# A change to a kernel

A Trainium2 kernel in raw Bass. Each change is traced through the code before it is run; then its result is given, and at the end why.

## The inputs

From the reference program:

~~~python
kernel_name = 'mk_conv_preact_d1_conv_nhwc256_90a124'
_drawn_inputs = setup_inputs
def setup_inputs(seed: int = 0):
    np.random.seed(seed)
    _w = jnp.asarray
    def _rec_inputs():
        import jax
        import jax.numpy as jnp
        _gk = jax.random.key(seed)
        x = -0.0003929 + 0.9999 * jax.random.normal(jax.random.fold_in(_gk, 1), (16, 64, 64, 256), jnp.float32)
        return x
    x = _rec_inputs()
    def _L0_conv_setup():
        import jax, jax.numpy as jnp
        import numpy as np
        B, H, W, C = (16, 64, 64, 256)
        key = jax.random.key(seed)
        k1, k2, k3 = jax.random.split(key, 3)
        x = jax.random.normal(k1, (B, H, W, C), dtype=jnp.float32)
        W_qkv = jax.random.normal(k2, (C, 3 * C), dtype=jnp.float32) / np.sqrt(C)
        W_out = jax.random.normal(k3, (C, C), dtype=jnp.float32) / np.sqrt(C)
        b_out = jnp.zeros((C,), dtype=jnp.float32)
        return {'x': x, 'W_qkv': W_qkv, 'W_out': W_out, 'b_out': b_out}
    _L0_conv_all = _L0_conv_setup()
    _L0_conv_in = {k: v for k, v in _L0_conv_all.items() if k in ('W_qkv', 'W_out', 'b_out', )}
    del _L0_conv_all
    return {
        "x": x,
        "L0_conv_W_qkv": _L0_conv_in["W_qkv"],
        "L0_conv_W_out": _L0_conv_in["W_out"],
        "L0_conv_b_out": _L0_conv_in["b_out"],
    }
def setup_inputs(seed=0):
    import zlib
    import numpy as np
    out = dict(_drawn_inputs(seed))
    spreads = {'L0_conv_b_out': (0.0, 0.1)}
    factors = {}
    for name, (base, spread) in spreads.items():
        noise = np.random.default_rng([zlib.crc32(name.encode()), seed]).standard_normal(out[name].shape)
        drawn = base * np.exp(spread * noise) if base else spread * noise
        out[name] = jnp.asarray(drawn.astype(out[name].dtype))
    for name, factor in factors.items():
        out[name] = (out[name] * factor).astype(out[name].dtype)
    return out
~~~

## The kernel

This version passes the check below. Parts that the changes do not touch are left out, as marked.

~~~python
from contextlib import ExitStack
import concourse.bass as bass
from concourse import mybir
ALU = mybir.AluOpType
ACT = mybir.ActivationFunctionType
AX_X = mybir.AxisListType.X
F32 = mybir.dt.float32
F32R = mybir.dt.float32r
P = 128
GROUPS = 32
EPS = 1e-5
TILES = 4
CH = TILES * P
NCH = 8
HALF = NCH // 2
# ... lines 16 to 18 left out
E_SLOTS = 4
S_SLOTS = 4
O_SLOTS = 4
def build(nc: bass.Bass, xt: bass.AP, xn: bass.AP, w: bass.AP, b_out: bass.AP, out: bass.AP):
    B, _, _, CB, _ = xt.shape
    C = CB * P
# ... lines 25 to 30 left out
    with ExitStack() as ctx:
        def sb(name, shape, dt=F32):
            return ctx.enter_context(nc.sbuf_tensor(name, shape, dt))
        def psum(name, shape):
            return ctx.enter_context(nc.psum_tensor(name, shape, F32))
        def sem(name):
            return ctx.enter_context(nc.semaphore(name))
        XT = NCH + len(DOUBLED)
        xt_hi = sb("xt_hi", [P, XT, CB, CH], F32R)
        with nc.sbuf_tensor("xt_raw", [P, XT, CB, CH], F32) as xt_raw:
            pass
        xt_lo = sb("xt_lo", [P, XT, CB, CH], F32R)
        with nc.sbuf_tensor("e_raw", [P, NCH, TILES, C], F32) as e_raw:
            pass
        e_lo = sb("e_lo", [P, NCH, TILES, C], F32R)
        e_hi = sb("e_hi", [P, E_SLOTS, TILES, C], F32R)
        x_hi = sb("x_hi", [P, X_SLOTS, TILES, C + 2], F32R)
        with nc.sbuf_tensor("x_raw", [P, X_SLOTS, TILES, C], F32) as x_raw:
            pass
        x_lo = sb("x_lo", [P, X_SLOTS, TILES, C], F32R)
        xs = sb("xs", [P, S_SLOTS, CH])
        with nc.sbuf_tensor("w_setup", [P, 2, CB, C], F32) as w_setup:
            pass
        o_stage = sb("o_stage", [P, O_SLOTS, CH])
        wv_t, wo = w_setup[:, 0], w_setup[:, 1]
        wk = sb("wk", [P, CB, C])
        wk_hi = sb("wk_hi", [P, CB, C], F32R)
        wk_lo = sb("wk_lo", [P, CB, C], F32R)
        wq_t = sb("wq_t", [P, CB, C])
        wq_r = sb("wq_r", [P, CB, C])
        wvo = sb("wvo", [P, CB, C])
        wvo_r = sb("wvo_r", [P, CB, C])
        wq_sum = sb("wq_sum", [P, C])
        b_col = sb("b_col", [P, CB])
        ones = sb("ones", [P, P])
        zero_eye = sb("zero_eye", [P, 3 * P])
        ident = zero_eye[:, P:2 * P]
# ... lines 68 to 75 stand in the diff
        m_hi = sb("m_hi", [P, CB, C], F32R)
        m_lo = sb("m_lo", [P, CB, C], F32R)
        bn = sb("bn", [P, CB, NCH, 6])
        mv = sb("mv", [P, CB, 2])
        dev = sb("dev", [P, CB])
        var2 = sb("var2", [P, CB])
        var_eps = sb("var_eps", [P, CB])
        neg_mean = sb("neg_mean", [P, 2, CB])
        rstd = sb("rstd", [P, 2, CB])
        m_blk = sb("m_blk", [P, 2, CB])
        wait_holder = sb("wait_holder", [P, 1])
        m_all = sb("m_all", [P, CB])
        dm = sb("dm", [P, 2, CB])
        alpha = sb("alpha", [P, 2, CB])
        z0 = sb("z0", [P, CB])
        z = sb("z", [P, CB])
        rz = sb("rz", [P, CB])
        b_mean = sb("b_mean", [P, CB])
        bias = sb("bias", [P, CB])
        ps_k = psum("ps_k", [P, 2, 2, 2 * C])
# ... lines 96 to 101 stand in the diff
        xs_loaded = [sem(f"xs_loaded{s}") for s in range(S_SLOTS)]
        stored = [sem(f"stored{s}") for s in range(O_SLOTS)]
        filled = sem("filled")
        consts_ready = sem("consts_ready")
        setup_ps = sem("setup_ps")
        setup_sb = sem("setup_sb")
        bn_done = sem("bn_done")
        mv_ready = sem("mv_ready")
        mean_ps = sem("mean_ps")
        mean_read = sem("mean_read")
        var2_ready = sem("var2_ready")
        var_ps = sem("var_ps")
        var_eps_ready = sem("var_eps_ready")
        rstd_ready = sem("rstd_ready")
        wk_hi_ready = sem("wk_hi_ready")
        wk_ready = sem("wk_ready")
        wvo_r_ready = sem("wvo_r_ready")
        xt_hi_ready = sem("xt_hi_ready")
        xt_lo_ready = sem("xt_lo_ready")
        x_hi_ready = sem("x_hi_ready")
        x_lo_ready = sem("x_lo_ready")
# ... lines 123 to 133 stand in the diff
        alpha_ready = sem("alpha_ready")
        sub_done = sem("sub_done")
        e_ready = sem("e_ready")
        e_hi_ready = sem("e_hi_ready")
        e_lo_ready = sem("e_lo_ready")
        g_ps = sem("g_ps")
        acc0_ready = sem("acc0_ready")
        z0_ready = sem("z0_ready")
        z_ready = sem("z_ready")
        rz_ready = sem("rz_ready")
        wq_r_ready = sem("wq_r_ready")
# ... lines 145 to 168 left out
        def _(sp):
            def row(ap, n):
                return ap[bass.ds(n, 1)].rearrange("a p n -> (a p) n")
            def load_xt(b, parity, j):
                sp.dma_start(xt_raw[:, slot(j, parity)].rearrange("p c n -> p (c n)"),
                             row(xt_chunks, b * NCH + j)).then_inc(xt_loaded[j], 16)
            def load_x(b, j):
                sp.dma_start(x_raw[:, j % X_SLOTS].rearrange("p t c -> p (t c)"),
                             row(xn_chunks, b * NCH + j)).then_inc(x_loaded[j % X_SLOTS], 16)
            def load_xs(b, q):
                src = xt_halves[bass.ds(b * NCH + q // CB, 1)][:, :, q % CB, :].rearrange("a p n -> (a p) n")
                sp.dma_start(xs[:, q % S_SLOTS, :], src).then_inc(xs_loaded[q % S_SLOTS], 16)
            def store(b, u, h):
                sp.wait_ge(o_ready, b * (CB * NCH) + CB * u + h + 1)
                q = CB * u + h
                sp.dma_start(row(out_halves, b * (NCH * CB) + EMIT_ORDER[u] * CB + h),
# ... lines 185 to 192 stand in the diff
            for j in DOUBLED:
                sp.wait_ge(bn_done, CB * (j + 1))
                sp.wait_ge(xt_hi_ready, j + 1)
                load_xt(1, 1, j)
            for q in range(S_SLOTS):
                load_xs(1, q)
            for q in range(S_SLOTS, CB * NCH):
                sp.wait_ge(bn_done, NCH * CB + q - S_SLOTS + 1)
                load_xs(1, q)
            def period(b, parity, more, more2):
                for j in range(X_SLOTS, NCH):
                    sp.wait_ge(g_ps, b * NCH + (j - X_SLOTS + 1))
                    load_x(b, j)
                if more2:
                    for q in range(S_SLOTS):
                        sp.wait_ge(bn_done, b * (NCH * CB) + 2 * NCH * CB - S_SLOTS + q + 1)
                        load_xs(b + 2, q)
                if more:
                    for j in range(X_SLOTS):
                        sp.wait_ge(g_ps, b * NCH + (j + NCH - X_SLOTS + 1))
                        load_x(b + 1, j)
                for u, j in enumerate(EMIT_ORDER):
                    if more2 or (more and j not in DOUBLED):
                        sp.wait_ge(e_ps, b * (CB * NCH) + CB * u + CB)
# ... lines 217 to 222 left out
                    if more2 and u < 6:
                        for q in range(S_SLOTS + 2 * u, S_SLOTS + 2 * u + 2):
                            sp.wait_ge(bn_done, b * (NCH * CB) + 2 * NCH * CB + q - S_SLOTS + 1)
                            load_xs(b + 2, q)
            images(sp, period)
            for s in stored:
                sp.wait_ge(s, 16 * B * NCH * CB // O_SLOTS)
        @block.gpsimd
        def _(pool):
            nc.gpsimd.memset(ones[:], 1.0).then_inc(consts_ready, 1)
            nc.gpsimd.memset(neg_half[:], -0.5).then_inc(consts_ready, 1)
            nc.gpsimd.memset(x_hi[:].bitcast(F32)[:, :, :, C:C + 2], 1.0).then_inc(consts_ready, 1)
            nc.gpsimd.memset(zero_eye[:], 0.0).then_inc(filled, 1)
            pool.wait_ge(filled, 1)
            nc.gpsimd.affine_select(out=ident, in_=ident, compare_op=ALU.not_equal, fill=1.0, base=0,
                                    pattern=[[-1, P]], channel_multiplier=1).then_inc(consts_ready, 1)
# ... lines 239 to 244 left out
            nc.gpsimd.affine_select(out=g3, in_=g3, compare_op=ALU.is_ge, fill=0.0, base=GC - 1,
                                    pattern=[[GC, P // GC], [0, GC]], channel_multiplier=-1).then_inc(consts_ready, 1)
# ... lines 247 to 250 left out
                s = slot(j, parity)
                nc.gpsimd.tensor_tensor(xt_lo[:, s], xt_raw[:, s], xt_hi[:, s].bitcast(F32),
                                        ALU.subtract).then_inc(xt_lo_ready, 1)
            def x_low(b, j):
                pool.wait_ge(x_hi_ready, b * NCH + (j + 1))
                s = j % X_SLOTS
                nc.gpsimd.tensor_tensor(x_lo[:, s], x_raw[:, s], x_hi[:, s, :, 0:C].bitcast(F32),
                                        ALU.subtract).then_inc(x_lo_ready, 1)
            def rstd_of(b, parity):
                pool.wait_ge(var_eps_ready, b + 1)
                nc.gpsimd.tensor_tensor(rstd[:, parity], var_eps[:], neg_half[:], ALU.pow).then_inc(rstd_ready, 1)
# ... lines 262 to 267 stand in the diff
                x_low(0, j)
            def period(b, parity, more, more2):
                if more:
                    for j in DOUBLED:
                        xt_low(b + 1, 1 - parity, j)
                x_low(b, 4)
                if more:
                    rstd_of(b + 1, 1 - parity)
                for j in range(5, NCH):
                    x_low(b, j)
                if more:
# ... lines 279 to 285 left out
        def _(pe):
            def k_mm(parity, j, t, ws, xs_, c, start, stop):
                return nc.tensor.matmul(ps_k[:, j % 2, t // 2, (t % 2) * C:(t % 2 + 1) * C],
# ... lines 289 to 291 left out
            def keys_high(b, parity, j, t0, t1):
                if t0 == 0:
                    pe.wait_ge(xt_hi_ready, b * NCH + (j + 1))
                    if j == 0:
                        pe.wait_ge(wk_ready, b + 1)
                    if j >= 2:
                        pe.wait_ge(max_done, b * (2 * NCH) + (2 * j - 2))
# ... lines 299 to 304 left out
                for t in range(t0, t1):
                    for c in range(CB):
                        last = k_mm(parity, j, t, 0, 1, c, False, c == CB - 1)
                    if t % 2 == 1:
                        last.then_inc(k_ps, 1)
            def keys(b, parity, j):
                keys_high(b, parity, j, 0, TILES)
                keys_low(b, parity, j, 0, TILES)
            def keys_tiles(b, parity, j, t0, t1):
                for t in range(t0, t1):
                    keys_high(b, parity, j, t, t + 1)
# ... lines 316 to 330 stand in the diff
                pe.wait_ge(mv_ready, b + 1)
                nc.tensor.matmul(ps_k[:, 1, 0, 0:CB], grp[:], mv[:, :, 0], start=True, stop=True).then_inc(mean_ps, 1)
            def stats_var(b):
                pe.wait_ge(var2_ready, b + 1)
                nc.tensor.matmul(ps_k[:, 1, 1, 0:CB], grp[:], var2[:], start=True, stop=True).then_inc(var_ps, 1)
            def gather_high(b, j):
                pe.wait_ge(e_hi_ready, b * NCH + (j + 1))
                if j == 0:
                    pe.wait_ge(sub_done, b * NCH + HALF)
                if j == HALF and not (isinstance(b, int) and b == 0):
                    pe.wait_ge(o_ready, b * (CB * NCH))
                pe.wait_ge(x_lo_ready, b * NCH + (j + 1))
                for t in range(TILES):
                    for d in range(CB):
                        w_ = e_hi[:, j % E_SLOTS, t, d * P:(d + 1) * P]
                        nc.tensor.matmul(ps_g[j // HALF][:, d, 0:C + 2], w_, x_hi[:, j % X_SLOTS, t, :],
                                         start=(j % HALF == 0 and t == 0), stop=False, skip_group_check=True)
                        nc.tensor.matmul(ps_g[j // HALF][:, d, 0:C], w_, x_lo[:, j % X_SLOTS, t, :],
                                         start=False, stop=False, skip_group_check=True)
            def gather_low(b, j):
                pe.wait_ge(e_lo_ready, b * NCH + (j + 1))
                for t in range(TILES):
                    for d in range(CB):
                        last = nc.tensor.matmul(ps_g[j // HALF][:, d, 0:C + 2], e_lo[:, j, t, d * P:(d + 1) * P],
                                                x_hi[:, j % X_SLOTS, t, :], start=False,
                                                stop=(j % HALF == HALF - 1 and t == TILES - 1),
                                                skip_group_check=True)
                last.then_inc(g_ps, 1)
            def gather(b, j):
                gather_high(b, j)
                gather_low(b, j)
            def combine_u(b):
                pe.wait_ge(wq_r_ready, b * CB + CB)
                for c in range(CB):
                    for d in range(CB):
                        if c == 0:
                            pe.wait_ge(acc_ready, b * CB + (d + 1))
                        last = nc.tensor.matmul(ps_g0[:, c, 0:C], acc[:, d, c * P:(c + 1) * P], wq_r[:, d, :],
                                                start=(d == 0), stop=(d == CB - 1))
                    last.then_inc(u_ps, 1)
            def combine_m(b):
                pe.wait_ge(wvo_r_ready, b + 1)
                pe.wait_ge(u_ready, b + 1)
                for i in range(CB):
                    for c in range(CB):
                        last = nc.tensor.matmul(ps_g0[:, i, 0:C], u_sb[:, c, i * P:(i + 1) * P], wvo_r[:, c, :],
                                                start=(c == 0), stop=(c == CB - 1))
                    last.then_inc(m_ps, 1)
            def bias_sum(b, parity):
                pe.wait_ge(m_full_ready, b + 1)
                for h in range(CB):
                    for c in range(CB):
                        last = nc.tensor.matmul(ps_g0[:, 0, h:h + 1], m_full[:, c, h * P:(h + 1) * P],
# ... lines 384 to 386 left out
            def emit_high(b, parity, u, h):
                if u > 0:
                    pe.wait_ge(o_ready, b * (CB * NCH) + (CB * (u - 1) + h + 1))
                elif h == 0:
                    pe.wait_ge(m_hi_ready, b + 1)
                s = slot(EMIT_ORDER[u], parity)
                for n, x_ in enumerate((xt_hi, xt_lo)):
                    for c in range(CB):
                        nc.tensor.matmul(ps_e[:, h, :], m_hi[:, c, h * P:(h + 1) * P], x_[:, s, c, :],
                                         start=(n == 0 and c == 0), stop=False, skip_group_check=True)
            def emit_low(b, parity, u, h):
                if u == 0 and h == 0:
                    pe.wait_ge(m_lo_ready, b + 1)
                s = slot(EMIT_ORDER[u], parity)
                for c in range(CB):
                    last = nc.tensor.matmul(ps_e[:, h, :], m_lo[:, c, h * P:(h + 1) * P], xt_hi[:, s, c, :],
                                            start=False, stop=(c == CB - 1), skip_group_check=True)
                last.then_inc(e_ps, 1)
            def emit(b, parity, u):
                for h in range(CB):
# ... lines 407 to 413 stand in the diff
                                            start=(e == 0), stop=(e == CB - 1))
            last.then_inc(setup_ps, 1)
# ... lines 416 to 424 stand in the diff
                    turn_max(0, 0)
                elif j == 5:
                    spread_max(0, 0)
            def period(b, parity, more, more2):
# ... lines 429 to 445 stand in the diff
                    keys_tiles(n, np_, 0, 0, 4)
                combine_u(b)
                if more:
                    keys_tiles(n, np_, 1, 0, 2)
# ... lines 450 to 460 stand in the diff
                    if more:
                        if u == 5:
                            keys_high(n, np_, 4, 0, TILES)
                            turn_max(n, 0)
                            keys_low(n, np_, 4, 0, TILES)
                            spread_max(n, 0)
                        else:
                            keys(n, np_, u - 1)
                    emit(b, parity, u)
                if more:
                    keys(n, np_, 7)
            images(pe, period)
        @block.scalar
        def _(act):
            def xt_high(b, parity, j):
                act.wait_ge(xt_loaded[j], b * 16 + 16)
                s = slot(j, parity)
                nc.scalar.activation(xt_hi[:, s], xt_raw[:, s], ACT.Copy).then_inc(xt_hi_ready, 1)
            def x_high(b, j):
                act.wait_ge(x_loaded[j % X_SLOTS], b * 32 + 16 * (j // X_SLOTS) + 16)
                s = j % X_SLOTS
                nc.scalar.activation(x_hi[:, s, :, 0:C], x_raw[:, s], ACT.Copy).then_inc(x_hi_ready, 1)
            def keys_out(b, j, h):
                act.wait_ge(k_ps, b * (2 * NCH) + (2 * j + h + 1))
                nc.scalar.activation(e_raw[:, j, 2 * h:2 * h + 2, :].rearrange("p t c -> p (t c)"),
# ... lines 486 to 497 stand in the diff
            def wvo_scaled(b, parity):
                act.wait_ge(rstd_ready, b + 1)
                for c in range(CB):
                    last = nc.scalar.activation(wvo_r[:, c, :], wvo[:, c, :], ACT.Copy,
                                                scale=rstd[:, parity, c:c + 1])
                last.then_inc(wvo_r_ready, 1)
            def wk_high(b, parity):
                act.wait_ge(rstd_ready, b + 1)
                for c in range(CB):
                    last = nc.scalar.activation(wk_hi[:, c, :], wk[:, c, :], ACT.Copy, scale=rstd[:, parity, c:c + 1])
                last.then_inc(wk_hi_ready, 1)
            def wq_scaled(b):
                act.wait_ge(rz_ready, b + 1)
                for d in range(CB):
                    nc.scalar.activation(wq_r[:, d, :], wq_t[:, d, :], ACT.Copy,
                                         scale=rz[:, d:d + 1]).then_inc(wq_r_ready, 1)
            def emit(b, u):
                for h in range(CB):
                    act.wait_ge(e_ps, b * (CB * NCH) + (CB * u + h + 1))
                    if u == 0 and h == 0:
                        act.wait_ge(bias_ready, b + 1)
                    q = CB * u + h
                    if not (isinstance(b, int) and b == 0 and q < O_SLOTS):
                        act.wait_ge(stored[q % O_SLOTS], b * (16 * NCH * CB // O_SLOTS) + 16 * (q // O_SLOTS))
                    nc.scalar.activation(o_stage[:, q % O_SLOTS, :], ps_e[:, h, :], ACT.Identity,
# ... lines 523 to 549 stand in the diff
                keys_out(b, 7, 1)
                if more:
# ... lines 552 to 564 stand in the diff
                    x_high(n, 0)
                    keys_out(n, 0, 1)
                    x_high(n, 1)
                    keys_out(n, 1, 0)
                    x_high(n, 2)
                    keys_out(n, 1, 1)
                    x_high(n, 3)
                emit(b, 0)
                emit(b, 1)
                if more:
                    xt_high(n, np_, 2)
                emit(b, 2)
                if more:
                    xt_high(n, np_, 3)
                    keys_out(n, 2, 0)
                    keys_out(n, 2, 1)
                    xt_high(n, np_, 4)
                emit(b, 3)
                if more:
                    keys_out(n, 3, 0)
                    keys_out(n, 3, 1)
                    xt_high(n, np_, 5)
                emit(b, 4)
                if more:
                    keys_out(n, 4, 0)
# ... lines 590 to 611 stand in the diff
        def _(dve):
            def bn_first(j):
                dve.wait_ge(xt_loaded[j], 16)
                for c in range(CB):
                    nc.vector.bn_stats(bn[:, c, j, :], xt_raw[:, j, c, :]).then_inc(bn_done, 1)
            def bn_half(b, q):
                dve.wait_ge(xs_loaded[q % S_SLOTS], b * (16 * NCH * CB // S_SLOTS) - 16 * NCH * CB // S_SLOTS
                            + 16 * (q // S_SLOTS) + 16)
                if q == 0:
                    dve.wait_ge(mv_ready, b)
                nc.vector.bn_stats(bn[:, q % CB, q // CB, :], xs[:, q % S_SLOTS, :]).then_inc(bn_done, 1)
            def bn_sum(b):
                dve.wait_ge(bn_done, b * (NCH * CB) + NCH * CB)
                nc.vector.memset(wait_holder[:], 0.0)
                for c in range(CB):
                    last = nc.vector.bn_aggr(mv[:, c, :], bn[:, c, :, :].rearrange("p k s -> p (k s)"))
                last.then_inc(mv_ready, 1)
            def mean_of(b, parity):
                dve.wait_ge(mean_ps, b + 1)
                nc.vector.tensor_tensor(dev[:], mv[:, :, 0], ps_k[:, 1, 0, 0:CB], ALU.subtract)
                nc.vector.tensor_scalar(neg_mean[:, parity, :], ps_k[:, 1, 0, 0:CB], -1.0, None,
                                        ALU.mult).then_inc(mean_read, 1)
                dve.wait_ge(mean_read, b + 1)
                for c in range(CB):
                    last = nc.vector.tensor_scalar(var2[:, c:c + 1], dev[:, c:c + 1], dev[:, c:c + 1], mv[:, c, 1:2],
                                                   ALU.mult, ALU.add)
                last.then_inc(var2_ready, 1)
            def var_of(b):
                dve.wait_ge(var_ps, b + 1)
                nc.vector.tensor_scalar(var_eps[:], ps_k[:, 1, 1, 0:CB], EPS, None, ALU.add).then_inc(var_eps_ready, 1)
            def wk_low(b, parity):
                dve.wait_ge(wk_hi_ready, b + 1)
                for c in range(CB):
                    last = nc.vector.scalar_tensor_tensor(out=wk_lo[:, c, :], in0=wk[:, c, :],
                                                          scalar=rstd[:, parity, c:c + 1],
                                                          in1=wk_hi[:, c, :].bitcast(F32),
                                                          op0=ALU.mult, op1=ALU.subtract)
# ... lines 649 to 680 stand in the diff
                for d in range(CB):
                    last = nc.vector.tensor_scalar(dm[:, :, d], m_blk[:, :, d], m_all[:, d:d + 1], None, ALU.subtract)
                last.then_inc(dm_ready, 1)
            def shift(b, j):
                blk = j // HALF
                src = (ps_g0, ps_k[:, 0])[blk]
                if j % HALF == 0:
                    dve.wait_ge(bc_ps, b * 2 + (blk + 1))
                nc.vector.tensor_tensor(e_raw[:, j], e_raw[:, j],
# ... lines 690 to 696 stand in the diff
                dve.wait_ge(g_ps, b * NCH + HALF)
                dve.wait_ge(alpha_ready, b + 1)
                nc.vector.tensor_tensor(z0[:], ps_g0[:, :, C], alpha[:, 0, :], ALU.mult).then_inc(z0_ready, 1)
                for d in range(CB):
                    last = nc.vector.tensor_scalar(acc[:, d, :], ps_g0[:, d, 0:C], alpha[:, 0, d:d + 1], None, ALU.mult)
                last.then_inc(acc0_ready, 1)
            def take_second(b):
                dve.wait_ge(g_ps, b * NCH + NCH)
                dve.wait_ge(z0_ready, b + 1)
                for d in range(CB):
                    last = nc.vector.scalar_tensor_tensor(out=z[:, d:d + 1], in0=ps_e[:, d, C:C + 1],
                                                          scalar=alpha[:, 1, d:d + 1], in1=z0[:, d:d + 1],
                                                          op0=ALU.mult, op1=ALU.add)
# ... lines 710 to 713 left out
                for d in range(CB):
                    nc.vector.scalar_tensor_tensor(out=acc[:, d, :], in0=ps_e[:, d, 0:C], scalar=alpha[:, 1, d:d + 1],
                                                   in1=acc[:, d, :], op0=ALU.mult, op1=ALU.add).then_inc(acc_ready, 1)
# ... lines 717 to 721 left out
            def take_u(b, parity):
                for c in range(CB):
                    dve.wait_ge(u_ps, b * CB + (c + 1))
                    last = nc.vector.scalar_tensor_tensor(out=u_sb[:, c, :], in0=wq_sum[:],
                                                          scalar=neg_mean[:, parity, c:c + 1], in1=ps_g0[:, c, 0:C],
                                                          op0=ALU.mult, op1=ALU.add)
                last.then_inc(u_ready, 1)
            def take_m(b, parity):
                for i in range(CB):
                    dve.wait_ge(m_ps, b * CB + (i + 1))
                    last = nc.vector.scalar_tensor_tensor(out=m_hi[:, i, :], in0=ps_g0[:, i, 0:C],
                                                          scalar=rstd[:, parity, i:i + 1], in1=eye[i],
                                                          op0=ALU.mult, op1=ALU.add)
                last.then_inc(m_hi_ready, 1)
                for i in range(CB):
                    last = nc.vector.scalar_tensor_tensor(out=m_full[:, i, :], in0=ps_g0[:, i, 0:C],
                                                          scalar=rstd[:, parity, i:i + 1], in1=eye[i],
                                                          op0=ALU.mult, op1=ALU.add)
# ... lines 740 to 743 left out
            def bias_of(b):
                dve.wait_ge(bias_ps, b + 1)
                dve.wait_ge(b_mean_ready, b + 1)
                if not (isinstance(b, int) and b == 0):
                    dve.wait_ge(o_ready, b * (CB * NCH))
                nc.vector.tensor_tensor(bias[:], ps_g0[:, 0, 0:CB], b_mean[:], ALU.add).then_inc(bias_ready, 1)
            for j in range(NCH):
                bn_first(j)
            bn_sum(0)
            mean_of(0, 0)
            var_of(0)
            wk_low(0, 0)
            for j in range(HALF):
# ... lines 757 to 772 stand in the diff
            e_low(0, 0)
            shift(0, 2)
            key_maxes(0, 6)
# ... lines 776 to 805 stand in the diff
                take_u(b, parity)
                if more:
# ... lines 808 to 846 stand in the diff
    import concourse.bacc as bacc
    from concourse.bass_utils import run_bass_kernel_spmd
    x = np.asarray(inputs["x"])
    B, H, W, C = x.shape
    CB = C // P
    xt = np.ascontiguousarray(x.reshape(B, NCH, CH, CB, P).transpose(0, 1, 4, 3, 2))
    xn = np.ascontiguousarray(x.reshape(B, NCH, TILES, P, C).transpose(0, 1, 3, 2, 4))
    w_qkv, w_out = np.asarray(inputs["L0_conv_W_qkv"]), np.asarray(inputs["L0_conv_W_out"])
    parts = (w_qkv[:, C:2 * C], w_qkv[:, 0:C].T, w_qkv[:, 2 * C:3 * C].T, w_out)
    w = np.ascontiguousarray(np.stack([a.reshape(CB, P, C).transpose(1, 0, 2) for a in parts], axis=1))
# ... lines 857 to 867 left out
~~~

## The check

Each version is built for the chip and then run in the instruction-level simulator with its race detector on. The run must end, and the outputs must be finite and agree with the reference within bounds. A version can fail by a data race, a semaphore race, a deadlock, NaN or inf, wrong values, a read of memory that it has not written, or a refusal by the build. The simulator fills memory that was never written with NaN and refuses most reads of bytes that still belong to an earlier tile. The race detector takes semaphore waits and drains, with what follows from them, as order. Queue order serves between TensorE's matmuls and transposes, except in the row-tile case below; on another engine it does not order a compute instruction's write after an earlier compute instruction's read, whatever the distance. It also counts as data races, when nothing orders them, two engines on one PSUM bank and 32-partition quadrant, reads included; two matmuls from different row tiles of one tiling mode into one bank and quadrant; and two Pool instructions in which different Q7 cores both read or both write the same 16 partitions, the cores being counted from each operand's start partition. A wait on an engine's compute instruction covers its earlier compute instructions. Most reads of SBUF or PSUM bytes last written under another tensor's name are refused, padding included.

## Change 1, to the kernel above

~~~diff
--- before.py
+++ after.py
@@ -68,8 +68,7 @@
         eye = [zero_eye[:, P:3 * P], zero_eye[:, 0:2 * P]]
         grp = sb("grp", [P, P])
         neg_half = sb("neg_half", [P, CB])
-        mx = sb("mx", [P, TILES * C])
-        diag = sb("diag", [P, CB, P])
+        mx = sb("mx", [P, 2 * C])
         acc = sb("acc", [P, CB, C])
         u_sb = sb("u_sb", [P, CB, C])
         m_full = acc
@@ -96,6 +95,7 @@
         ps_g0 = psum("ps_g0", [P, CB, CH])
         ps_e = psum("ps_e", [P, CB, CH])
         ps_g = (ps_g0, ps_e)
+        wk_loaded = sem("wk_loaded")
         w_loaded = sem("w_loaded")
         xt_loaded = [sem(f"xt_loaded{j}") for j in range(NCH)]
         x_loaded = [sem(f"x_loaded{s}") for s in range(X_SLOTS)]
@@ -123,11 +123,8 @@
         k_ps = sem("k_ps")
         k_out = sem("k_out")
         max_done = sem("max_done")
-        fold_a = sem("fold_a")
-        fold_done = sem("fold_done")
         t_ps = sem("t_ps")
         m_blk_ready = sem("m_blk_ready")
-        diag_ready = sem("diag_ready")
         bc_ps = sem("bc_ps")
         m_all_ready = sem("m_all_ready")
         dm_ready = sem("dm_ready")
@@ -185,8 +182,9 @@
                              o_stage[:, q % O_SLOTS, :]).then_inc(stored[q % O_SLOTS], 16)
             for j in range(NCH):
                 load_xt(0, 0, j)
-            for i, to in enumerate((wk, wq_t, wv_t, wo)):
-                sp.dma_start(to[:] if i < 2 else to, w[:, i]).then_inc(w_loaded, 16)
+            sp.dma_start(wk[:], w[:, 0]).then_inc(wk_loaded, 16)
+            for i, to in enumerate((wq_t[:], wv_t, wo)):
+                sp.dma_start(to, w[:, i + 1]).then_inc(w_loaded, 16)
             sp.dma_start(b_col[:], b_out).then_inc(w_loaded, 16)
             for j in range(X_SLOTS):
                 load_x(0, j)
@@ -262,6 +260,7 @@
             for j in range(5):
                 xt_low(0, 0, j, first=True)
             rstd_of(0, 0)
+            pool.wait_ge(wk_ready, 1)
             for j in range(5, NCH):
                 xt_low(0, 0, j, first=True)
             for j in range(X_SLOTS):
@@ -316,15 +315,18 @@
                     keys_low(b, parity, j, t, t + 1)
             def turn_max(b, blk):
                 to = (ps_g0, ps_k[:, 0])[blk]
-                pe.wait_ge(fold_done, b * 2 + (blk + 1))
+                pe.wait_ge(max_done, b * (2 * NCH) + (NCH * blk + NCH))
                 for d in range(CB):
-                    last = nc.tensor.transpose(to[:, 0, d * P:(d + 1) * P], mx[:, d * P:(d + 1) * P], ident)
+                    for h in range(2):
+                        last = nc.tensor.transpose(to[:, 0, (2 * d + h) * P:(2 * d + h + 1) * P],
+                                                   mx[:, h * C + d * P:h * C + (d + 1) * P], ident)
                 last.then_inc(t_ps, 1)
             def spread_max(b, blk):
                 to = (ps_g0, ps_k[:, 0])[blk]
-                pe.wait_ge(diag_ready, b * 2 + (blk + 1))
+                pe.wait_ge(m_blk_ready, b * 2 + (blk + 1))
                 for d in range(CB):
-                    last = nc.tensor.matmul(to[:, 1, d * P:(d + 1) * P], ones[:], diag[:, d, :],
+                    last = nc.tensor.matmul(to[:, 1, d * P:(d + 1) * P],
+                                            m_blk[:, blk, d:d + 1].broadcast_to([P, P]), ident,
                                             start=(d == 0), stop=True, skip_group_check=True)
                 last.then_inc(bc_ps, 1)
             def stats_mean(b):
@@ -407,7 +409,11 @@
                     emit_high(b, parity, u, h)
                     emit_low(b, parity, u, h)
             pe.wait_ge(consts_ready, 5)
-            pe.wait_ge(w_loaded, 80)
+            stats_mean(0)
+            stats_var(0)
+            keys(0, 0, 0)
+            keys(0, 0, 1)
+            pe.wait_ge(w_loaded, 64)
             for c in range(CB):
                 for e in range(CB):
                     last = nc.tensor.matmul(ps_g0[:, c, 0:C], wv_t[:, e, c * P:(c + 1) * P], wo[:, e, :],
@@ -416,9 +422,7 @@
             for d in range(CB):
                 last = nc.tensor.matmul(ps_e[:, 0, 0:C], ones[:], wq_t[:, d, :], start=(d == 0), stop=(d == CB - 1))
             last.then_inc(setup_ps, 1)
-            stats_mean(0)
-            stats_var(0)
-            for j in range(NCH):
+            for j in range(2, NCH):
                 keys(0, 0, j)
                 if j == 4:
                     pe.wait_ge(setup_sb, 2)
@@ -429,17 +433,13 @@
                 gather(b, 0)
                 gather_high(b, 1)
                 turn_max(b, 1)
+                if more:
+                    stats_mean(b + 1)
                 gather_low(b, 1)
                 spread_max(b, 1)
-                gather_high(b, 2)
-                if more:
-                    stats_mean(b + 1)
-                gather_low(b, 2)
-                gather_high(b, 3)
                 if more:
                     stats_var(b + 1)
-                gather_low(b, 3)
-                for j in range(HALF, NCH):
+                for j in range(2, NCH):
                     gather(b, j)
                 n, np_ = b + 1, 1 - parity
                 if more:
@@ -450,11 +450,11 @@
                 combine_m(b)
                 if more:
                     keys_tiles(n, np_, 1, 2, 4)
-                for h in range(CB):
-                    emit_high(b, parity, 0, h)
+                emit_high(b, parity, 0, 0)
                 bias_sum(b, parity)
-                for h in range(CB):
-                    emit_low(b, parity, 0, h)
+                emit_low(b, parity, 0, 0)
+                emit_high(b, parity, 0, 1)
+                emit_low(b, parity, 0, 1)
                 emit(b, parity, 1)
                 emit(b, parity, 2)
                 for u in range(3, NCH):
@@ -486,12 +486,10 @@
                                      ps_k[:, j % 2, h, :], ACT.Copy).then_inc(k_out, 1)
             def exps(b, j):
                 act.wait_ge(sub_done, b * NCH + (j + 1))
-                nc.scalar.activation(e_raw[:, j], e_raw[:, j], ACT.Exp).then_inc(e_ready, 1)
-            def e_high(b, j):
-                act.wait_ge(e_ready, b * NCH + (j + 1))
                 if j >= E_SLOTS:
                     act.wait_ge(g_ps, b * NCH + (j - E_SLOTS + 1))
-                nc.scalar.activation(e_hi[:, j % E_SLOTS], e_raw[:, j], ACT.Copy).then_inc(e_hi_ready, 1)
+                nc.scalar.activation(e_hi[:, j % E_SLOTS], e_raw[:, j], ACT.Exp).then_inc(e_hi_ready, 1)
+                nc.scalar.activation(e_raw[:, j], e_raw[:, j], ACT.Exp).then_inc(e_ready, 1)
             def scales(b):
                 act.wait_ge(dm_ready, b + 1)
                 nc.scalar.activation(alpha[:], dm[:], ACT.Exp).then_inc(alpha_ready, 1)
@@ -523,27 +521,26 @@
                                          bias=bias[:, h:h + 1]).then_inc(o_ready, 1)
             for j in range(NCH):
                 xt_high(0, 0, j)
-            act.wait_ge(setup_ps, 1)
-            nc.scalar.activation(wvo[:], ps_g0[:, :, 0:C], ACT.Copy).then_inc(setup_sb, 1)
-            act.wait_ge(setup_ps, 2)
-            nc.scalar.activation(wq_sum[:], ps_e[:, 0, 0:C], ACT.Copy).then_inc(setup_sb, 1)
             wk_high(0, 0)
             act.wait_ge(consts_ready, 5)
             for j in range(X_SLOTS):
                 x_high(0, j)
                 keys_out(0, j, 0)
                 keys_out(0, j, 1)
+                if j == 1:
+                    act.wait_ge(setup_ps, 1)
+                    nc.scalar.activation(wvo[:], ps_g0[:, :, 0:C], ACT.Copy).then_inc(setup_sb, 1)
+                    act.wait_ge(setup_ps, 2)
+                    nc.scalar.activation(wq_sum[:], ps_e[:, 0, 0:C], ACT.Copy).then_inc(setup_sb, 1)
             act.wait_ge(setup_sb, 2)
             for j in range(4, NCH):
                 if j >= 6:
                     exps(0, 2 * j - 12)
-                    e_high(0, 2 * j - 12)
                 if j < 7:
                     keys_out(0, j, 0)
                     keys_out(0, j, 1)
                 if j >= 6:
                     exps(0, 2 * j - 11)
-                    e_high(0, 2 * j - 11)
             def period(b, parity, more, more2):
                 n, np_ = b + 1, 1 - parity
                 keys_out(b, 7, 0)
@@ -552,13 +549,13 @@
                     for j in DOUBLED:
                         xt_high(n, np_, j)
                 wvo_scaled(b, parity)
-                scales(b)
                 for j in range(HALF, NCH):
                     x_high(b, j)
+                    if j == HALF:
+                        scales(b)
                     exps(b, j)
-                    e_high(b, j)
-                    if j == 5 and more:
-                        wk_high(n, np_)
+                if more:
+                    wk_high(n, np_)
                 wq_scaled(b)
                 if more:
                     keys_out(n, 0, 0)
@@ -590,22 +587,18 @@
                     keys_out(n, 4, 1)
                     xt_high(n, np_, 6)
                     exps(n, 0)
-                    e_high(n, 0)
                 emit(b, 5)
                 if more:
                     exps(n, 1)
-                    e_high(n, 1)
                     keys_out(n, 5, 0)
                     keys_out(n, 5, 1)
                     xt_high(n, np_, 7)
                 emit(b, 6)
                 if more:
                     exps(n, 2)
-                    e_high(n, 2)
                     keys_out(n, 6, 0)
                     keys_out(n, 6, 1)
                     exps(n, 3)
-                    e_high(n, 3)
                 emit(b, 7)
             images(act, period)
         @block.vector
@@ -649,32 +642,23 @@
                 last.then_inc(wk_ready, 1)
             def key_max(b, j, h):
                 dve.wait_ge(k_out, b * (2 * NCH) + (2 * j + h + 1))
-                to = mx[:, h * 2 * C:(h + 1) * 2 * C]
-                if j % HALF == 0:
+                if j % HALF == 0 and h == 0:
                     if j or not (isinstance(b, int) and b == 0):
                         dve.wait_ge(t_ps, b * 2 + j // HALF)
-                    nc.vector.tensor_copy(to, ps_k[:, j % 2, h, :]).then_inc(max_done, 1)
+                    nc.vector.tensor_copy(mx[:], ps_k[:, j % 2, h, :]).then_inc(max_done, 1)
                     return
-                dve.wait_ge(max_done, b * (2 * NCH) + (2 * j - 2 + h + 1))
-                nc.vector.tensor_tensor(to, ps_k[:, j % 2, h, :], to, ALU.max).then_inc(max_done, 1)
+                dve.wait_ge(max_done, b * (2 * NCH) + (2 * j + h))
+                nc.vector.tensor_tensor(mx[:], ps_k[:, j % 2, h, :], mx[:], ALU.max).then_inc(max_done, 1)
             def key_maxes(b, j):
                 key_max(b, j, 0)
                 key_max(b, j, 1)
-            def fold(b, blk):
-                dve.wait_ge(max_done, b * (2 * NCH) + (NCH * blk + NCH))
-                nc.vector.tensor_tensor(mx[:, 0:2 * C], mx[:, 0:2 * C], mx[:, 2 * C:4 * C], ALU.max).then_inc(fold_a, 1)
-                dve.wait_ge(fold_a, b * 2 + (blk + 1))
-                nc.vector.tensor_tensor(mx[:, 0:C], mx[:, 0:C], mx[:, C:2 * C], ALU.max).then_inc(fold_done, 1)
             def block_max(b, blk):
                 src = (ps_g0, ps_k[:, 0])[blk]
                 dve.wait_ge(t_ps, b * 2 + (blk + 1))
-                nc.vector.tensor_reduce(m_blk[:, blk, :], src[:, 0, 0:C].rearrange("p (d n) -> p d n", d=CB),
+                nc.vector.tensor_reduce(m_blk[:, blk, :], src[:, 0, :].rearrange("p (d n) -> p d n", d=CB),
                                         AX_X, ALU.max).then_inc(m_blk_ready, 1)
-                dve.wait_ge(m_blk_ready, b * 2 + (blk + 1))
-                for d in range(CB):
-                    last = nc.vector.tensor_scalar(diag[:, d, :], ident, m_blk[:, blk, d:d + 1], None, ALU.mult)
-                last.then_inc(diag_ready, 1)
             def block_scales(b):
+                dve.wait_ge(m_blk_ready, b * 2 + 2)
                 nc.vector.tensor_reduce(m_all[:], m_blk[:].rearrange("p k d -> p d k"), AX_X,
                                         ALU.max).then_inc(m_all_ready, 1)
                 dve.wait_ge(m_all_ready, b + 1)
@@ -690,7 +674,7 @@
                                         src[:, 1, 0:C].unsqueeze(1).broadcast_to([P, TILES, C]),
                                         ALU.subtract).then_inc(sub_done, 1)
             def e_low(b, j):
-                dve.wait_ge(e_hi_ready, b * NCH + (j + 1))
+                dve.wait_ge(e_ready, b * NCH + (j + 1))
                 nc.vector.tensor_tensor(e_lo[:, j], e_raw[:, j], e_hi[:, j % E_SLOTS].bitcast(F32),
                                         ALU.subtract).then_inc(e_lo_ready, 1)
             def take_first(b):
@@ -757,16 +741,14 @@
                 key_maxes(0, j)
                 for q in range(2 * j, 2 * j + 2):
                     bn_half(1, q)
-            fold(0, 0)
             for q in range(8, 12):
                 bn_half(1, q)
+            block_max(0, 0)
             key_maxes(0, 4)
-            dve.wait_ge(consts_ready, 5)
-            block_max(0, 0)
             for q in range(12, 14):
                 bn_half(1, q)
+            shift(0, 0)
             key_maxes(0, 5)
-            shift(0, 0)
             shift(0, 1)
             for q in range(14, 16):
                 bn_half(1, q)
@@ -776,30 +758,32 @@
             shift(0, 3)
             for j in range(1, HALF):
                 e_low(0, j)
+            bn_sum(1)
             def period(b, parity, more, more2):
                 n, np_ = b + 1, 1 - parity
+                def bn_halves(q0, q1):
+                    if more2:
+                        for q in range(q0, q1):
+                            bn_half(b + 2, q)
                 key_maxes(b, 7)
-                fold(b, 1)
-                if more:
-                    bn_sum(n)
                 block_max(b, 1)
+                if more:
+                    mean_of(n, np_)
                 block_scales(b)
                 mean_bias(b, parity)
                 shift(b, 4)
                 if more:
-                    mean_of(n, np_)
+                    var_of(n)
                 shift(b, 5)
                 e_low(b, 4)
-                if more:
-                    var_of(n)
                 take_first(b)
                 shift(b, 6)
                 e_low(b, 5)
                 shift(b, 7)
-                if more:
-                    wk_low(n, np_)
                 e_low(b, 6)
                 e_low(b, 7)
+                if more:
+                    wk_low(n, np_)
                 take_second(b)
                 if more:
                     key_max(n, 0, 0)
@@ -808,39 +792,31 @@
                     key_max(n, 0, 1)
                 take_m(b, parity)
                 bias_of(b)
-                if more:
-                    key_maxes(n, 1)
+                if not more:
+                    return
+                key_maxes(n, 1)
+                bn_halves(0, 4)
+                key_maxes(n, 2)
+                bn_halves(4, 8)
+                key_maxes(n, 3)
+                block_max(n, 0)
+                bn_halves(8, 10)
+                shift(n, 0)
+                key_maxes(n, 4)
+                bn_halves(10, 12)
+                shift(n, 1)
+                e_low(n, 0)
+                shift(n, 2)
+                key_maxes(n, 5)
+                bn_halves(12, 14)
+                e_low(n, 1)
+                shift(n, 3)
+                e_low(n, 2)
+                key_maxes(n, 6)
+                bn_halves(14, 16)
+                e_low(n, 3)
                 if more2:
-                    for q in range(8):
-                        bn_half(b + 2, q)
-                if more:
-                    key_maxes(n, 2)
-                if more2:
-                    for q in range(8, 12):
-                        bn_half(b + 2, q)
-                if more:
-                    key_maxes(n, 3)
-                    fold(n, 0)
-                if more2:
-                    for q in range(12, 14):
-                        bn_half(b + 2, q)
-                if more:
-                    block_max(n, 0)
-                    shift(n, 0)
-                    key_maxes(n, 4)
-                    shift(n, 1)
-                    e_low(n, 0)
-                if more2:
-                    for q in range(14, 16):
-                        bn_half(b + 2, q)
-                if more:
-                    shift(n, 2)
-                    key_maxes(n, 5)
-                    e_low(n, 1)
-                    shift(n, 3)
-                    e_low(n, 2)
-                    key_maxes(n, 6)
-                    e_low(n, 3)
+                    bn_sum(b + 2)
             images(dve, period)
 def kernel(**inputs):
     import numpy as np
~~~

### Trace

1. The diff, hunk by hunk.
- `mx` shrinks to [P, 512], `diag` goes, `wk_loaded` is new, and `fold_a`, `fold_done`, `diag_ready` go.
- SP: `wk` increments `wk_loaded`; four DMAs remain on `w_loaded`.
- Pool: `wait_ge(wk_ready, 1)` before `xt_low` 5..7.
- `turn_max`: four transposes, gated by `max_done`. `spread_max`: broadcast `m_blk` as stationary operand, gated by `m_blk_ready`.
- PE prologue: stats and keys 0, 1 move ahead of `w_loaded >= 64`. PE period: stats move earlier, and emit 0 is reordered around `bias_sum`.
- ACT: `exps` writes `e_hi` by Exp, then `e_raw` in place; `e_high` goes; setup copies, `scales` and `wk_high` move.
- DVE: single running `mx`; `fold` goes; `e_low` waits on `e_ready`; `block_max`, `bn_sum`, `mean_of`, `var_of`, `wk_low` move.

2. Weight semaphores. `w_loaded` gets `wq_t`, `wv_t`, `wo`, `b_col`: 4 × 16 = 64, matching the new PE wait. Who waits on `wk_loaded`? The name appears only at its declaration and at `sp.dma_start(wk[:], w[:, 0]).then_inc(wk_loaded, 16)`. All lines of `wk_high` are printed; its only wait is `rstd_ready`. `wk_low` waits on `wk_hi_ready` only. Any left-out line is unchanged from the old version, where `wk_loaded` did not exist, so no wait on it exists anywhere.

3. How was `wk` ordered before? PE waited `w_loaded >= 80`, all five DMAs, and ran the setup matmuls. ACT waited `setup_ps >= 1` and `>= 2` before `wk_high(0, 0)`. That chain ordered the read after the DMA. Both links are now gone: the setup waits sit at `j == 1`, after `wk_high(0, 0)`, and `w_loaded` no longer counts `wk`.

4. What now precedes `wk_high(0, 0)`? ACT waits `xt_loaded[0..7] >= 16`, then `rstd_ready >= 1`. That chain runs back through Pool `var_eps_ready`, DVE `var_ps`, PE `var2_ready`, `mean_ps`, `mv_ready`, `bn_done`, `xt_loaded`, and `consts_ready`. PE issues `stats_mean(0)` and `stats_var(0)` before its `w_loaded` wait. The `xt` loads were issued before the `wk` DMA and say nothing about it. The Trainium skill, "DMA: Bandwidth & Descriptors", states that only the full semaphore count shows a DMA's data landed, and completion is not first-in-first-out per issuing engine. So the DMA write of `wk` and the ScalarE read `nc.scalar.activation(wk_hi[:, c, :], wk[:, c, :], ...)` are unordered. The DVE read in `wk_low(0, 0)` inherits the gap. The 256 KiB load probably lands during the statistics chain, so stale bytes are less likely than a reported race.

5. `exps` on ACT, j = 0. The first activation reads `e_raw[:, 0]` and writes `e_hi[:, 0]`; the next writes `e_raw[:, 0]` in place. No wait on `e_hi_ready` and no drain lies between them. The check states that outside TensorE queue order does not order a write after an earlier read. This is a write-after-read race on `e_raw`, on every call, first at `exps(0, 0)` in the prologue (j = 6), if the stated rule also covers an instruction that itself reads what it overwrites in place. The slot wait on `g_ps >= b*8 + j - 3` for j ≥ 4 did move over with the `e_hi` write. `e_low` waiting on `e_ready` covers both activations.

6. Running `mx`, b = 0. `key_max(0,0,0)` copies; `max_done` becomes 1. (0,0,1) waits 1, (0,1,0) waits 2, (0,3,1) waits 7 and gives 8. `turn_max(0,0)` waits 8. (0,4,0) waits `t_ps >= 1` before overwriting `mx`; (1,0,0) waits `t_ps >= 2`. (0,7,1) waits 15 and gives 16, which `turn_max(0,1)` awaits. The counts agree, and `keys_high` waits `2j - 2` as before.

7. Transpose layout. Column block `2d + h` receives `mx[:, h*256 + d*128 : ...]`, channels of block d. Blocks 0..3 fill 512 fp32, one bank. `rearrange("p (d n) -> p d n", d=2)` gives d = 0 columns 0..255 and d = 1 columns 256..511, so the maximum per channel is right. For blk 1 the target `ps_k[:, 0, 0]` last held keys j = 6, read before `max_done` 16.

8. `spread_max`. The stationary `lhsT[k, m] = m_blk[k, blk, d]` against `ident` gives `out[m, n] = m_blk[n]`, the same as ones times diag. Whether the builder accepts a step-0 stationary operand, the Trainium skill does not say; a refusal is possible. The overwrite of `m_blk[:, 0]` by `block_max(1, 0)` follows `shift(0, 0)`, which waited `bc_ps >= 1`. The removed `dve.wait_ge(consts_ready, 5)` guarded `ident` on DVE; PE's own wait still precedes DVE through `mean_ps`.

9. Moved stats in `ps_k[:, 1]`. `stats_mean(b+1)` writes bank `[1, 0]` after `turn_max(b, 1)` waited `max_done >= 16b + 16`, covering DVE's and, through `k_out`, ACT's reads of keys 7. `stats_var` writes `[1, 1]`, a different bank, under the same cover. In the prologue `keys(0,0,1)` follows `wk_ready >= 1`, issued after `mean_of` and `var_of` on DVE.

10. Deadlock check of the period. DVE: `key_maxes(7)`, `block_max` (needs `turn_max`), `mean_of` (needs `stats_mean`, whose `mv_ready >= b + 2` comes from the earlier `bn_sum`), `shift(4)` (needs `spread_max`), `var_of`. PE follows the same order, and `gather_low(b, 1)` needs only `e_low(b, 1)` from the previous period. `take_first` needs `alpha_ready` and `g_ps >= 4`; ACT runs `x_high(b, 4)`, then `scales`, needing `dm_ready` from `block_scales`, which is earlier. Pool's new `wk_ready` wait follows `rstd_of(0, 0)`, so `wk_high` and `wk_low` can proceed. No cycle shows. The wait lines of `xt_low` are left out.

11. `bn_sum` counts. The prologue gives `mv_ready` 1 and 2; period b gives b + 3 when `more2`. `bn_sum(b + 2)` writes `mv` after `mean_of(b + 1)` read it; intermediate waits on PE semaphores follow from `var2_ready`, which covers those reads.

12. Emit reorder. `emit_high(0, 1)` now comes after `emit_low(0, 0)` and targets bank `ps_e[:, 1]`, while ACT reads bank 0. `bias_sum` writes `ps_g0[:, 0]`, apart from both. Each group keeps one `start`, and `e_ps` still counts h = 0 then h = 1.

13. Weighing. Two unordered pairs follow from the printed lines on every schedule. The first met is the `wk` DMA against `wk_high(0, 0)`, since `wk_loaded` is never awaited. The second is the read then write of `e_raw` inside `exps(0, 0)`. The first falls under data race. A build refusal of the broadcast stationary operand would come earlier but rests on no stated rule, and a read of unwritten `wk` needs an unlikely timing. The forecast is a failure by data race.

Verdict before the run: it fails with a data race (chance of passing: 4 in 100).

### Result

The version failed with a data race.

~~~text
RaceCondition: Single-core race (core 0)
READ(wk) without proper synchronization with prior op WRITE(wk) that updates wk_loaded to 16, but this READ only waited on wk_loaded >= 0. The prior op is SDMA packets on HWDGE queue of SP (qSPDynamicHW) engines 0,1,2,3,4,5,6,7,8,9,10,11,12,13,14,15 (#8 on engine 0).
Prior Instruction I-60 :  SP DMACopy out=[dt.float32@wk_set:[[512, 128], [1, 512]]] in=[dt.float32@in_w_dram_set:[[2048, 128], [1, 512]]] queue=qSPDynamicHW mode=Copy oob_is_err=True cce_op=AluOpType.bypass single_packet=False ant_dge_precooked=True  update:S[wk_loaded]+=16
Current Instruction I-5125 : ACT Activation wait:S[rstd_ready]>=1 out=[dt.float32r@wk_hi_set:[[512, 128], [1, 256]]] in=[dt.float32@wk_set:[[512, 128], [1, 256]], 0, dt.float32@rstd_set:[[4, 128], [1, 1]], 0] func=ActivationFunctionType.Copy 
~~~

## Trying a fix

Steps 2 to 4 found this fault: the reader I-5125, `wk_high(0, 0)`, waits only `rstd_ready` >= 1, while writer I-60 raises `wk_loaded` to 16. A wait for 16 ahead of that call also covers `wk_low`. Step 5's `e_raw` overwrite inside `exps` gets a wait on `e_hi_ready` as well.

~~~diff
--- before.py
+++ after.py
@@ -490,4 +490,5 @@
                     act.wait_ge(g_ps, b * NCH + (j - E_SLOTS + 1))
                 nc.scalar.activation(e_hi[:, j % E_SLOTS], e_raw[:, j], ACT.Exp).then_inc(e_hi_ready, 1)
+                act.wait_ge(e_hi_ready, b * NCH + (j + 1))
                 nc.scalar.activation(e_raw[:, j], e_raw[:, j], ACT.Exp).then_inc(e_ready, 1)
             def scales(b):
@@ -522,4 +523,5 @@
             for j in range(NCH):
                 xt_high(0, 0, j)
+            act.wait_ge(wk_loaded, 16)
             wk_high(0, 0)
             act.wait_ge(consts_ready, 5)
~~~

One DMA raises `wk_loaded`, so 16 means that all of `wk` has landed; the DMA depends on nothing from ScalarE. The preceding activation brings `e_hi_ready` to `b * NCH + j + 1`, so the second wait can be met and orders the overwrite. Neither wait closes a cycle. The remaining risk is a race hidden by the first one, in the moved statistics or in left-out lines; the printed counts agree, so a pass is likely. Chance of passing: 85 in 100.

The patched version passed the check.

The run confirms that the patched version passes the check; it was not run on a chip. The `wk_loaded` wait cures the reported fault, and could equally stand at the head of `wk_high`. The `e_hi_ready` wait rests on the check's stated rule, that outside TensorE queue order does not order a write after an earlier read; no run reported a race on `e_raw`. The rest of the change stays.

## Why change 1 failed

The rule is in the Trainium skill, "DMA: Bandwidth & Descriptors": a DMA's data has landed only once its semaphore shows the full 16. Before the change the read was protected twice: by ACT's `setup_ps` waits, and by `rstd_ready` itself, because `stats_mean(0)` and `stats_var(0)` followed PE's wait for `w_loaded` >= 80 (5 × 16, `wk` included). They now precede PE's `w_loaded` wait. On a chip a late load would put stale bytes into `wk_hi` (not run).

The trace in hindsight. Steps 2 to 4 decided it. Step 3 named only the `setup_ps` route of the old order and missed the one through `rstd_ready`.

Step 5's "This is a write-after-read race on `e_raw`, on every call" applied the check's stated rule on queue order, but no run bears it out: the message names `wk` alone, and the patched version already holds a wait between the two activations.

The result settles step 8's doubt: the build accepts the broadcast stationary operand. Step 10 rested partly on the left-out waits of `xt_low`; the patched version ran to its end.

To carry over. When a load is split onto a new semaphore, find, ahead of every reader, a wait for its full count (16 for each DMA), either on the reader's own engine or through a semaphore of an engine that has waited. When setup waits are moved later, list the reads that they ordered indirectly through another engine.
